# Graph convolution, routed expert FFN, relational basis layer, and binned FFN

A Trainium2 kernel in raw Bass, and a series of changes to it. Each change is traced through the code, then its result is given.

The kernel runs a graph convolution, a routed expert layer in windows of 64 token slots, a relational layer built from basis matrices, and a final layer that picks a weight by bin. Experts go two to a pair and four pairs to a round: the first and last rounds are written out and the middle ones run in a `Fori` on Scalar, Vector and Tensor. Scalar copies fp32 operands into a high part (`whi`, `xg`, `hiT`, `yy`, `zz`), Vector or Pool subtracts to get the low part, and Tensor multiplies the parts into the eight banks of `ps`. Bank 5 holds the transposed one-hots of each pair and, once, the edge sums that Vector copies out for Pool's scatter into `table`. Every order between engines comes from counting semaphores such as `s_uhi`, `s_ulo`, `s_uused`, `s_PT` and `s_csps`.

## The inputs

The reference program's inputs, by name, type and shape:

~~~text
x: float32 [256, 512]
src: int32 [4352]
dst: int32 [4352]
edge_type_32: int32 [4352]
edge_weight1: float32 [4352, 1]
L0_gnn_weight: float32 [512, 512]
L0_gnn_bias: float32 [512]
L0_ffn_gate_w: float32 [64, 512]
L0_ffn_gate_b: float32 [64]
L0_ffn_w1: float32 [64, 512, 256]
L0_ffn_w3: float32 [64, 512, 256]
L0_ffn_w2: float32 [64, 256, 512]
L1_gnn_bases: float32 [8, 512, 512]
L1_gnn_w_comp: float32 [32, 8]
L1_gnn_h_bias: float32 [512]
L1_ffn_W: float32 [8, 512, 512]
~~~

## The kernel

This version passes the check below. Parts that the changes do not touch are left out, as marked.

~~~python
import concourse.bass as bass
from concourse import mybir
from contextlib import ExitStack
def build(nc, x, src, dst, etype, ew, w0, bias0, gate_w, gate_b, w1, w3, w2, bases, w_comp, bias1, wf, out):
    fp32, bf16, i32, u32 = mybir.dt.float32, mybir.dt.bfloat16, mybir.dt.int32, mybir.dt.uint32
    f32r = mybir.dt.float32r
    ALU = mybir.AluOpType
    ACT = mybir.ActivationFunctionType
    AX = mybir.AxisListType.X
    P = 128
    N, D = x.shape
    T = N // P
    K = D // P
    EDGES = src.shape[0]
    EC = EDGES // P
    E, _, M = w1.shape
    MC = M // P
    R, B = w_comp.shape
    NBIN = wf.shape[0]
    G, TOPG, TOPK, SCALE = 8, 4, 8, 2.5
    GE = E // G
    EPS = 1e-5
    BINS = [-1.5, -1.0, -0.5, 0.0, 0.5, 1.0, 1.5]
    W = 64
    NRING = 4
    PR = 4
    ROUNDS = E // 2 // PR
    EARLY = 2
    EDGE_ROUND = 1
    U = K * D
    NP = E // 2
    NOVMAX = 32
    NEG, TAKEN = -1.0e30, -3.0e30
    CELLS = N * N
    ROWS = CELLS + P
    table = nc.dram_tensor("cell_table", [ROWS, B], fp32, kind="Internal").ap()
    ctx = ExitStack()
    with ctx:
        def sb(name, shape, dt=fp32):
            return ctx.enter_context(nc.sbuf_tensor(name, shape, dt))
        def sem(name):
            return ctx.enter_context(nc.semaphore(name))
# ... lines 43 to 114 left out
        NH = EC // 2
# ... lines 116 to 151 left out
        PT = fr[:, 3840:4352].rearrange("p (u t s) -> p u t s", u=2, t=T)
# ... lines 153 to 156 left out
        def cells(w, b):
            return w[:, b % 2, U:U + T * N].rearrange("p (t d) -> p t d", t=T)
        hT3 = fr[:, 4096:6144].rearrange("p (h k n) -> p h k n", h=2, k=K)
        def own_slots(blocks):
            return blocks.rearrange("p a (j s) -> p a j s", j=3)[:, :, 0::2, :]
        ps = ctx.enter_context(nc.psum_tensor("ps", [P, 8, 512], fp32))
# ... lines 163 to 208 left out
            def load_unit(slot, e):
                one = bass.ds(e, 1)
                sp.dma_start(raw[:, slot, 0:U // 2], w1[one].rearrange("a (p k) m -> p (a k m)", k=K)).then_inc(s_unit[slot], 16)
                sp.dma_start(raw[:, slot, U // 2:U], w3[one].rearrange("a (p k) m -> p (a k m)", k=K)).then_inc(s_unit[slot], 16)
            def load_two(slot, e):
                sp.dma_start(raw2[:, slot, :], w2[bass.ds(e, 1)].rearrange("a (p k) m -> p (a k m)", k=MC)).then_inc(s_two[slot], 16)
            def load_units(q, slot, free=None):
                for i in range(2):
                    if free is not None:
                        sp.wait_ge(s_ulo, 2 * free + 2 * i + 2)
                    load_unit(slot + i, 2 * q + i)
            def load_twos(q, slot, free=None):
                for i in range(2):
                    if free is not None:
                        sp.wait_ge(s_2lo, free + i + 1)
                    load_two(slot + i, 2 * q + i)
# ... lines 225 to 261 left out
        def _(pool):
            gp = nc.gpsimd
            chain = [0]
            def link(ins):
                chain[0] += 1
                ins.then_inc(s_pool, 1)
                pool.wait_ge(s_pool, chain[0])
# ... lines 269 to 302 left out
            def two_lo(e, b, slot):
                pool.wait_ge(s_2hi, e + 1)
                gp.tensor_tensor(wlo[:, b, U:], raw2[:, slot, :], whi[:, b, U:].bitcast(fp32), ALU.subtract).then_inc(s_2lo, 1)
# ... lines 306 to 314 left out
            def scatter(c, one):
                if not (isinstance(c, int) and c == 0):
                    pool.wait_ge(s_scat, 16 * c)
                gp.tensor_copy(idx_now[:, :], idx[:, one])
                gp.tensor_copy(csum_now[:, :], csum[:, one, :].rearrange("p c b -> p (c b)")).then_inc(s_now, 1)
                pool.wait_ge(s_now, c + 1)
                gp.tensor_tensor(waiter[:, :], spare[:, :], spare[:, :], ALU.add)
                gp.indirect_dma_start(out=table, out_offset=bass.IndirectOffsetOnAxis(ap=idx_now[:, :], axis=0),
                                      in_=csum_now[:, :], in_offset=None, compute_op=ALU.add).then_inc(s_scat, 16)
# ... lines 324 to 350 left out
            for b in range(1, NBIN):
# ... lines 352 to 355 left out
                gp.tensor_tensor(zz[:, b % 2, 1], hT3[:, 1].bitcast(fp32),
                                 mrow[:, b, :].unsqueeze(1).to_broadcast([P, K, N]), ALU.mult).then_inc(s_hml, 1)
        @block.scalar
        def _(act):
# ... lines 360 to 372 left out
            act.wait_ge(s_T0, 1)
            sc.copy(hT[:, :, :], ps[:, 6:8, :].rearrange("p a (k n) -> p (a k) n", k=2)).then_inc(s_T0sb, 1)
            act.wait_ge(s_gT, 1)
            sc.copy(gT[:, :, :], ps[:, 4, 0:K * E].rearrange("p (k e) -> p k e", k=K)).then_inc(s_gTsb, 1)
            for t in range(T):
                act.wait_ge(s_y0, t + 1)
                sc.copy(y0[:, t, :], ps[:, t, :]).then_inc(s_y0sb, 1)
            act.wait_ge(s_zeroset, 1)
            tz = table.rearrange("(p r) b -> p (r b)", p=P)
# ... lines 382 to 384 left out
            for e in range(2):
                act.wait_ge(s_unit[e], 32)
                for half in range(2):
                    c = slice(half * U // 2, (half + 1) * U // 2)
                    sc.copy(whi[:, e, c], raw[:, e, c]).then_inc(s_uhi, 1)
            for g in range((EC + 3) // 4):
                n = min(4, EC - 4 * g)
                act.wait_ge(s_keyrow, g + 1)
                sc.copy(areg[:, g * 512:g * 512 + n * P], ps[:, g % 2, 0:n * P]).then_inc(s_keyrow_sb, 1)
            act.wait_ge(s_h1, 1)
            sc.copy(hb[:, 0], h[:, :, :]).then_inc(s_h1st, 1)
            act.wait_ge(s_hT, 1)
            sc.copy(hT[:, 0:2, :], ps[:, 2, :].rearrange("p (k n) -> p k n", k=2)).then_inc(s_hTsb, 1)
            act.wait_ge(s_logit, 1)
            sc.activation(scores[:, :, :], ps[:, 4, 0:T * E].rearrange("p (t e) -> p t e", t=T),
                          ACT.Sigmoid).then_inc(s_score, 1)
            act.wait_ge(s_rest, 1)
            sc.copy(hb[:, 1], h_r).then_inc(s_h1st, 1)
            act.wait_ge(s_rest, 2)
            sc.copy(hb[:, 2], h_r).then_inc(s_hb, 1)
            def early(p, n):
                return isinstance(p, int) and p < n
            def times(e, slot):
                return e // NRING + 1 if isinstance(e, int) else (e - slot) // NRING + 1
            def unit_hi(e, b, slot, fill, half):
                if half == 0:
                    act.wait_ge(s_unit[slot], 32 * (fill + 1))
                    if not early(e, 2):
                        act.wait_ge(s_uused, e - 1)
                c = slice(half * U // 2, (half + 1) * U // 2)
                sc.copy(whi[:, b, c], raw[:, slot, c]).then_inc(s_uhi, 1)
            def two_hi(e, b, slot, fill):
                act.wait_ge(s_two[slot], 16 * (fill + 1))
                if not early(e, 2):
                    act.wait_ge(s_used, e - 1)
                sc.copy(whi[:, b, U:], raw2[:, slot, :]).then_inc(s_2hi, 1)
            def gathered_hi(p, u):
                act.wait_ge(s_xgp, p + 1)
                sc.copy(xg[:, u, :, 0::3, :], ps[:, 0, :].rearrange("p (k i s) -> p k i s", k=K, i=2)).then_inc(s_xgh, 1)
            def y_hi(p):
                act.wait_ge(s_used, 2 * p + 2)
                sc.copy(yy[:, 0, :], ps[:, 4, :]).then_inc(s_yh, 1)
            def pair(p, j, r, last=False):
                u = j % 2
                at, nxt = 2 * u, 2 * (1 - u)
                fill = r * (PR // 2) + j // 2
                nfill = fill + u
                def cross(i):
                    act.wait_ge(s_uused, 2 * p + i + 1)
                    sc.copy(act13[i * W:(i + 1) * W, :], ps[(1 - i) * W:(2 - i) * W, 2 + i, :]).then_inc(s_cross, 1)
                cross(0)
                if not last:
                    unit_hi(2 * p + 2, 0, nxt, nfill, 0)
                    unit_hi(2 * p + 2, 0, nxt, nfill, 1)
                cross(1)
                if not last:
                    unit_hi(2 * p + 3, 1, nxt + 1, nfill, 0)
                    gathered_hi(p + 1, 1 - u)
                act.wait_ge(s_sum, 2 * p + 2)
                sc.activation(sg, act13[:, 0:M], ACT.Silu).then_inc(s_sg, 1)
                if not last:
                    unit_hi(2 * p + 3, 1, nxt + 1, nfill, 1)
                two_hi(2 * p, 0, at, fill)
                if not early(p, 1):
                    y_hi(p - 1)
                act.wait_ge(s_T, p + 1)
                sc.copy(own_slots(hiT[:, 0]), ps[:, 1, 0:MC * P].rearrange("p (m i s) -> p m i s", m=MC, i=2)).then_inc(s_Th, 1)
                act.wait_ge(s_PTp, p + 1)
                sc.copy(PT[:, u], ps[:, 5, 0:T * P].rearrange("p (t s) -> p t s", t=T)).then_inc(s_PT, 1)
                two_hi(2 * p + 1, 1, at + 1, fill)
            def round_(r, last=False):
                for j in range(PR):
                    pair(r * PR + j, j, r, last and j == PR - 1)
            def cells_hi(b):
                if b >= 2:
                    act.wait_ge(s_zp, b - 1)
                sc.copy(cells(whi, b), atab[:, :, :, b]).then_inc(s_ahi, 1)
            act.wait_ge(s_padded, 1)
            gathered_hi(0, 0)
            sc.activation(sg[:, 0:1], ones[:, 0:1], ACT.Silu)
            round_(0)
            with act.Fori(1, ROUNDS - 1) as r:
                round_(r)
            round_(ROUNDS - 1, last=True)
            def unit_hi_late(e):
                for half in range(2):
                    unit_hi(e, e % 2, e % NRING, e // NRING, half)
            unit_hi_late(E)
            y_hi(NP - 1)
            unit_hi_late(E + 1)
            act.wait_ge(s_ovtab, 1)
            nov = act.value_load(ov_i[0:1, NOVMAX:NOVMAX + 1], min_val=0, max_val=NOVMAX - 1)
            act.wait_ge(s_comb, NP)
            with act.If(nov > 0):
                with act.Fori(0, nov) as v:
                    act.wait_ge(o_xgp, v + 1)
                    sc.copy(xw, ps[:, 0, 0:K * W].rearrange("p (k s) -> p k s", k=K)).then_inc(o_xg, 1)
                    sc.copy(PTw[0:W, :], ps[0:W, 5, 0:T * P]).then_inc(o_PT, 1)
                    act.wait_ge(o_up, v + 1)
                    sc.activation(sg[0:W, :], ps[0:W, 2, 0:M], ACT.Silu).then_inc(o_silu, 1)
                    act.wait_ge(o_T, v + 1)
                    sc.copy(hw, ps[:, 1, 0:MC * P].rearrange("p (m s) -> p m s", m=MC)[:, :, 0:W]).then_inc(o_Tc, 1)
            def split_next(b):
                if b + 2 < B + NBIN:
                    unit_hi_late(E + b + 2)
            act.wait_ge(s_atab, 16)
            cells_hi(0)
            cells_hi(1)
            for t in range(T):
                act.wait_ge(s_h2, t + 1)
                sc.copy(h2s[:, 0, t], h[:, t, :]).then_inc(s_h2hi, 1)
            def links_hi(b):
                act.wait_ge(s_zp, b + 1)
                if b >= 2:
                    act.wait_ge(s_uused, E + b - 1)
                sc.copy(zz[:, b % 2, 0], ps[:, 2 * (b % 2):2 * (b % 2) + 2, :].rearrange("p a (k n) -> p (a k) n", k=2)).then_inc(s_zhi, 1)
            links_hi(0)
            for b in range(B):
                if b + 1 < B:
                    links_hi(b + 1)
                if b + 2 < B:
                    cells_hi(b + 2)
                split_next(b)
            act.wait_ge(s_h3T, 1)
            sc.copy(hT3[:, 0], ps[:, 4:6, :].rearrange("p a (k n) -> p (a k) n", k=2)).then_inc(s_h3Tsb, 1)
            for g in range(1, NBIN // 2):
                act.wait_ge(s_mrow, 2 * g + 2)
                sc.copy(mrow[:, 2 * g:2 * g + 2, :], ps[:, g, :].rearrange("p (b n) -> p b n", b=2)).then_inc(s_mrow_sb, 1)
            for b in range(B, B + NBIN):
                split_next(b)
        @block.vector
        def _(dve):
            v_ = nc.vector
            chain = [0]
            def link(ins):
                chain[0] += 1
                ins.then_inc(s_dve, 1)
                dve.wait_ge(s_dve, chain[0])
            def unit_lo(e, b, slot, half):
                c = slice(half * U // 2, (half + 1) * U // 2)
                dve.wait_ge(s_uhi, 2 * e + half + 1)
                v_.tensor_tensor(wlo[:, b, c], raw[:, slot, c], whi[:, b, c].bitcast(fp32), ALU.subtract).then_inc(s_ulo, 1)
            def rsqrt(out_, in_, add):
                link(v_.tensor_scalar(nw_v[:, :], in_, add, None, ALU.add))
                link(v_.tensor_scalar(nw_i[:, :], nw_v[:, :].bitcast(i32), 1, None, ALU.logical_shift_right))
                link(v_.tensor_scalar(out_.bitcast(i32), nw_i[:, :], -1.0, float(0x5F3759DF), ALU.mult, ALU.add))
                for _ in range(3):
                    link(v_.scalar_tensor_tensor(out=nw_t[:, :], in0=out_, scalar=-0.5, in1=nw_v[:, :],
                                                 op0=ALU.mult, op1=ALU.mult))
                    link(v_.tensor_tensor(nw_t[:, :], nw_t[:, :], out_, ALU.mult))
                    link(v_.scalar_tensor_tensor(out=out_, in0=nw_t[:, :], scalar=1.5, in1=out_,
                                                 op0=ALU.add, op1=ALU.mult))
            def norm_stats(begun=False):
                for t in range(0 if not begun else T, T):
                    link(v_.bn_stats(stats[:, t, :], xcur[:, t, :]))
                for t in range(T):
                    link(v_.bn_aggr(mv[:, t, :], stats[:, t, :]))
                rsqrt(rstd[:, :], mv[:, :, 1], EPS)
# ... lines 543 to 551 left out
            v_.scalar_tensor_tensor(out=key[:, :], in0=srcf[:, :], scalar=float(N), in1=dstf[:, :],
                                    op0=ALU.mult, op1=ALU.add).then_inc(s_key, 1)
            dve.wait_ge(s_const, 1)
            def onehots(c, one, j, first=False):
                if not first:
                    dve.wait_ge(s_ohread, c - NH + 1)
                v_.tensor_scalar(S1[:, j, :], iota_n[:, :], srcf[:, one], None, ALU.is_equal)
                v_.tensor_scalar(D1[:, j, :], iota_n[:, :], dstf[:, one], None, ALU.is_equal).then_inc(s_onehot, 1)
# ... lines 560 to 586 left out
            for t in range(T):
                v_.tensor_scalar(y0[:, t, :], y0[:, t, :], dinv[:, t:t + 1], None, ALU.mult).then_inc(s_y0d, 1)
            unit_lo(0, 0, 0, 0)
            unit_lo(0, 0, 0, 1)
# ... lines 591 to 604 left out
            v_.tensor_tensor(coef[:, :, :], ps[:, 5, 0:EC * B].rearrange("p (c b) -> p c b", b=B),
                             ew_sb[:, :].unsqueeze(2).to_broadcast([P, EC, B]), ALU.mult).then_inc(s_coef, 1)
            dve.wait_ge(s_score, 1)
            dve.wait_ge(s_gateb, 16)
# ... lines 609 to 643 left out
            link(v_.tensor_scalar(rankm[:, :, :], rankm[:, :, :], -1.0, None, ALU.add))
            def early(p, n):
                return isinstance(p, int) and p < n
            iota_b = iota_w[:, :].unsqueeze(1).to_broadcast([P, 2, W])
            def make_onehots(p, u):
                if not early(p, 2):
                    dve.wait_ge(s_PTp, p - 1)
                for t in range(T):
                    ranks = rankm[:, t, bass.ds(2 * p, 2)].unsqueeze(2).to_broadcast([P, 2, W])
                    last = v_.tensor_tensor(Pb[:, u, t].rearrange("p (i s) -> p i s", i=2), iota_b, ranks, ALU.is_equal)
                last.then_inc(s_P, 1)
# ... lines 655 to 663 left out
            v_.tensor_copy(cnt[:, :], ps[:, 5, T * E:T * E + E]).then_inc(s_sel, 1)
            def two_lo(e, b, slot, done):
                dve.wait_ge(s_2hi, e + 1)
                v_.tensor_tensor(wlo[:, b, U:], raw2[:, slot, :], whi[:, b, U:].bitcast(fp32), ALU.subtract).then_inc(done, 1)
            def gathered_lo(p, u):
                dve.wait_ge(s_xgh, p + 1)
                v_.tensor_tensor(xg[:, u, :, 1:3, :], ps[:, 0, :].rearrange("p (k i s) -> p k i s", k=K, i=2),
                                 xg[:, u, :, 0::3, :].bitcast(fp32), ALU.subtract).then_inc(s_xgl, 1)
            def slot_weights(p):
                dve.wait_ge(s_gsp, p + 1)
                for i in range(2):
                    rows = slice(i * W, (i + 1) * W)
                    last = v_.tensor_reduce(gs[rows, :], ps[rows, 1, MC * P + 3 * i:MC * P + 3 * i + 3], AX, ALU.add)
                last.then_inc(s_gs, 1)
            def y_lo(p):
                dve.wait_ge(s_yh, p + 1)
                v_.tensor_tensor(yy[:, 1, :], ps[:, 4, :], yy[:, 0, :].bitcast(fp32), ALU.subtract).then_inc(s_yl, 1)
            def pair(p, j, last=False, twos=False):
                u = j % 2
                at, nxt = 2 * u, 2 * (1 - u)
                def add_parts(i):
                    dve.wait_ge(s_cross, 2 * p + i + 1)
                    rows = slice(i * W, (i + 1) * W)
                    v_.tensor_tensor(act13[rows, :], act13[rows, :], ps[rows, 2 + i, :], ALU.add).then_inc(s_sum, 1)
                add_parts(0)
                if not last:
                    unit_lo(2 * p + 2, 0, nxt, 0)
                    unit_lo(2 * p + 2, 0, nxt, 1)
                add_parts(1)
                dve.wait_ge(s_gs, p + 1)
                dve.wait_ge(s_sg, p + 1)
                v_.scalar_tensor_tensor(out=hid, in0=act13[:, M:2 * M], scalar=gs[:, 0:1], in1=sg,
                                        op0=ALU.mult, op1=ALU.mult).then_inc(s_hid, 1)
                if not last:
                    gathered_lo(p + 1, 1 - u)
                    unit_lo(2 * p + 3, 1, nxt + 1, 0)
                if twos:
                    two_lo(2 * p, 0, at, s_2last if last else s_2lo)
                if not early(p, 1):
                    y_lo(p - 1)
                dve.wait_ge(s_Th, p + 1)
                v_.tensor_tensor(own_slots(hiT[:, 1]), ps[:, 1, 0:MC * P].rearrange("p (m i s) -> p m i s", m=MC, i=2),
                                 own_slots(hiT[:, 0]).bitcast(fp32), ALU.subtract).then_inc(s_Tl, 1)
                if not last:
                    unit_lo(2 * p + 3, 1, nxt + 1, 1)
                    slot_weights(p + 1)
                if twos:
                    two_lo(2 * p + 1, 1, at + 1, s_2last if last else s_2lo)
            def round_(r, last=False):
                for j in range(PR):
                    p = r * PR + j
                    pair(p, j, last and j == PR - 1, twos=early(p, 2) or (last and j == PR - 1))
                    if not (last and j >= PR - 2):
                        make_onehots(p + 2, j % 2)
            def list_windows():
                dve.wait_ge(s_sel, 2)
                link(v_.tensor_scalar(ovc[:, :], cnt[:, :], float(W), None, ALU.is_gt))
                for q in range(2, N // W):
                    link(v_.scalar_tensor_tensor(out=ovc[:, :], in0=cnt[:, :], scalar=float(W * q), in1=ovc[:, :],
                                                 op0=ALU.is_gt, op1=ALU.add))
                link(v_.tensor_tensor_scan(out=oincl[:, :], data0=ones[:, 0:E], data1=ovc[:, :], initial=0.0,
                                           op0=ALU.mult, op1=ALU.add))
                link(v_.tensor_scalar(osel[:, :], oincl[:, :], pidx[:, 0:1], None, ALU.is_le))
                link(v_.tensor_reduce(ov_e[:, :], osel[:, :], AX, ALU.add))
                link(v_.tensor_tensor(osel[:, :], osel[:, :], ovc[:, :], ALU.mult))
                link(v_.tensor_reduce(ov_m[:, :], osel[:, :], AX, ALU.add))
                link(v_.tensor_tensor(ov_m[:, :], pidx[:, :], ov_m[:, :], ALU.subtract))
                link(v_.tensor_scalar(ov_m[:, :], ov_m[:, :], 1.0, float(W), ALU.add, ALU.mult))
                v_.tensor_scalar(ov_d[:, 0:NOVMAX], ident[:, 0:NOVMAX], ov_e[:, 0:1], None, ALU.mult)
                v_.tensor_scalar(ov_d[:, NOVMAX:], ident[:, 0:NOVMAX], ov_m[:, 0:1], None, ALU.mult).then_inc(s_ovd, 1)
                dve.wait_ge(s_coef, 1)
                link(v_.tensor_copy(coef3[:, :, 0, :], coef[:, :, :]))
                link(v_.tensor_tensor(coef[:, :, :], coef[:, :, :], coef3[:, :, 0, :], ALU.subtract))
                link(v_.tensor_copy(coef3[:, :, 1, :], coef[:, :, :]))
                link(v_.tensor_tensor(coef[:, :, :], coef[:, :, :], coef3[:, :, 1, :], ALU.subtract))
                v_.tensor_copy(coef3[:, :, 2, :], coef[:, :, :]).then_inc(s_ovd, 1)
            slot_weights(0)
            gathered_lo(0, 0)
            list_windows()
            round_(0)
            dve.wait_ge(s_csps, 1)
            v_.tensor_copy(dup[:, :], ps[:, 5, EC * B:EC * (B + 1)])
            v_.tensor_copy(csum[:, :, :], ps[:, 5, 0:EC * B].rearrange("p (c b) -> p c b", b=B)).then_inc(s_cellsum, 1)
            o = EC * (B + 1)
            v_.tensor_copy(ov_i[:, 0:NOVMAX], ps[:, 5, o:o + NOVMAX])
            v_.tensor_copy(ov_k[:, :], ps[:, 5, o + NOVMAX:o + 2 * NOVMAX]).then_inc(o_done, 1)
            v_.tensor_copy(ov_i[:, NOVMAX:NOVMAX + 1], oincl[:, E - 1:E]).then_inc(s_ovtab, 1)
            with dve.Fori(EDGE_ROUND, ROUNDS - 1) as r:
                round_(r)
            round_(ROUNDS - 1, last=True)
            def unit_lo_late(e):
                for half in range(2):
                    unit_lo(e, e % 2, e % NRING, half)
            def cells_lo(b):
                dve.wait_ge(s_ahi, b + 1)
                v_.tensor_tensor(cells(wlo, b), atab[:, :, :, b], cells(whi, b).bitcast(fp32), ALU.subtract).then_inc(s_alo, 1)
            unit_lo_late(E)
            y_lo(NP - 1)
            unit_lo_late(E + 1)
            dve.wait_ge(s_ovtab, 1)
            nov = dve.value_load(ov_i[0:1, NOVMAX:NOVMAX + 1], min_val=0, max_val=NOVMAX - 1)
            dve.wait_ge(s_comb, NP)
            with dve.If(nov > 0):
                with dve.Fori(0, nov) as v:
# ... lines 768 to 777 left out
                    v_.scalar_tensor_tensor(out=hid[0:W, :], in0=ps[0:W, 2, M:2 * M], scalar=gs[0:W, 0:1], in1=sg[0:W, :],
                                            op0=ALU.mult, op1=ALU.mult).then_inc(o_hh, 1)
                    dve.wait_ge(o_down, v + 1)
                    v_.tensor_copy(yw[0:W, :], ps[0:W, 4, :]).then_inc(o_y, 1)
                    dve.wait_ge(o_done, v + 2)
            dve.wait_ge(s_comb, NP)
            for t in range(T):
                link(v_.tensor_tensor(xcur[:, t, :], xcur[:, t, :], ps[:, 6 + t, :], ALU.add))
            norm_stats()
            for t in range(T):
                v_.tensor_scalar(h[:, t, :], xcur[:, t, :], mv[:, t, 0:1], rstd[:, t:t + 1],
                                 ALU.subtract, ALU.mult).then_inc(s_h2, 1)
            for t in range(T):
                dve.wait_ge(s_h2hi, t + 1)
                v_.tensor_tensor(h2s[:, 1, t], h[:, t, :], h2s[:, 0, t].bitcast(fp32), ALU.subtract).then_inc(s_h2lo, 1)
            cells_lo(1)
            dve.wait_ge(s_b1, 16)
# ... lines 795 to 798 left out
            def split_next(b):
                if b + 2 < B + NBIN:
                    unit_lo_late(E + b + 2)
            def links_lo(b):
                dve.wait_ge(s_zhi, b + 1)
                v_.tensor_tensor(zz[:, b % 2, 1], ps[:, 2 * (b % 2):2 * (b % 2) + 2, :].rearrange("p a (k n) -> p (a k) n", k=2),
                                 zz[:, b % 2, 0].bitcast(fp32), ALU.subtract).then_inc(s_zlo, 1)
            links_lo(0)
            for b in range(B):
# ... lines 808 to 818 left out
            for t in range(T):
                v_.tensor_scalar(h[:, t, :], xcur[:, t, :], mv[:, t, 0:1], rstd[:, t:t + 1],
                                 ALU.subtract, ALU.mult).then_inc(s_h3, 1)
            dve.wait_ge(s_h3, T)
            for t in range(T):
                link(v_.tensor_scalar(above[:, t, 1:NBIN], bins[:, 1:NBIN], h[:, t, 0:1], None, ALU.is_lt))
            v_.tensor_tensor(binm[:, :, :], above[:, :, 0:NBIN], above[:, :, 1:NBIN + 1], ALU.subtract).then_inc(s_mb, 1)
            dve.wait_ge(s_mrow, 2)
            v_.tensor_copy(mrow[:, 0:2, :], ps[:, 0, :].rearrange("p (b n) -> p b n", b=2)).then_inc(s_mrow_first, 1)
            def masked(b, part, done):
                if b >= 2:
                    dve.wait_ge(s_mrow_sb, b // 2)
                    dve.wait_ge(s_uused, E + B + b - 1)
                v_.tensor_tensor(zz[:, b % 2, part], hT3[:, part].bitcast(fp32),
                                 mrow[:, b, :].unsqueeze(1).to_broadcast([P, K, N]), ALU.mult).then_inc(done, 1)
            dve.wait_ge(s_mrow_first, 1)
            dve.wait_ge(s_h3Tsb, 1)
            masked(0, 0, s_hm)
            v_.tensor_tensor(hT3[:, 1], ps[:, 4:6, :].rearrange("p a (k n) -> p (a k) n", k=2),
                             hT3[:, 0].bitcast(fp32), ALU.subtract).then_inc(s_h3Tsb, 1)
            dve.wait_ge(s_h3Tsb, 2)
            masked(0, 1, s_hml_first)
            split_next(B - 1)
            for b in range(NBIN):
                if b + 1 < NBIN:
                    masked(b + 1, 0, s_hm)
                split_next(B + b)
            for t in range(T):
                dve.wait_ge(s_bin_out, t + 1)
                v_.tensor_tensor(xcur[:, t, :], xcur[:, t, :], ps[:, 6 + t, :], ALU.add).then_inc(s_fin, 1)
        @block.tensor
        def _(pe):
            mm = nc.tensor.matmul
            tr = nc.tensor.transpose
            def transpose_h(bank, done, ready=None):
                for t in range(T):
                    if ready is not None:
                        pe.wait_ge(ready, t + 1)
                    for k in range(K):
                        o = (k % 2) * N + t * P
                        last = tr(ps[:, bank + k // 2, o:o + P], h[:, t, k::K], ident[:, :])
                last.then_inc(done, 1)
            pe.wait_ge(s_const, 1)
            pe.wait_ge(s_h0, 1)
            transpose_h(6, s_T0)
            def count(c):
                pe.wait_ge(s_onehot, c + 1)
                for t in range(T):
                    last = mm(ps[:, 2 + t, 0:N], S1[:, c % NH, t * P:(t + 1) * P], D1[:, c % NH, :],
                              start=c == 0, stop=c == EC - 1)
                last.then_inc(s_ohread, 1)
# ... lines 870 to 895 left out
            def key_rows(g):
                if g >= 2:
                    pe.wait_ge(s_keyrow_sb, g - 1)
                for c in range(4 * g, min(4 * g + 4, EC)):
                    last = mm(ps[:, g % 2, (c % 4) * P:(c % 4 + 1) * P], key[:, c:c + 1].to_broadcast([P, P]),
                              ident[:, :], start=True, stop=True)
                last.then_inc(s_keyrow, 1)
# ... lines 903 to 906 left out
            for t in range(T):
                for st in range(T):
                    pe.wait_ge(s_y0d, st + 1)
                    last = mm(ps[:, 6 + t, :], adj[:, st, t * P:(t + 1) * P], y0[:, st, :],
                              start=st == 0, stop=st == T - 1)
# ... lines 912 to 917 left out
            pe.wait_ge(s_gTsb, 1)
            for t in range(T):
                for k in range(K):
                    last = mm(ps[:, 4, t * E:(t + 1) * E], hT[:, k, t * P:(t + 1) * P], gT[:, k, :],
                              start=k == 0, stop=k == K - 1)
            last.then_inc(s_logit, 1)
            def keep_clock_up(n):
                for _ in range(n):
                    mm(ps[:, 0, :], identb[:, :], hb[:, 0, 0, :], start=True, stop=True)
            pe.wait_ge(s_keyrow_sb, (EC + 3) // 4)
            pe.wait_ge(s_h1st, 1)
            keep_clock_up(24)
            pe.wait_ge(s_sel, 1)
            pe.wait_ge(s_coef, 1)
            mm(ps[:, 5, 0:E], before[:, :], sel[:, 0, :], start=True, stop=True)
            mm(ps[:, 5, E:2 * E], before[:, :], sel[:, 1, :], start=True, stop=False)
            mm(ps[:, 5, E:2 * E], ones[:, :], sel[:, 0, :], start=False, stop=True)
            mm(ps[:, 5, 2 * E:3 * E], ones[:, :], sel[:, 0, :], start=True, stop=False)
            mm(ps[:, 5, 2 * E:3 * E], ones[:, :], sel[:, 1, :], start=False, stop=True).then_inc(s_rank, 1)
            def split_product(out_, pairs, n, start=True, stop=True):
                for k in range(n):
                    (xh, xl), (wh, wl) = pairs(k)
                    mm(out_, xh, wh, start=start and k == 0, stop=False, skip_group_check=True)
                    mm(out_, xh, wl, start=False, stop=False, skip_group_check=True)
                    last = mm(out_, xl, wh, start=False, stop=stop and k == n - 1, skip_group_check=True)
                return last
            def gather(p, u):
                pe.wait_ge(s_P, p + 1)
                for k in range(K):
                    for i in range(3):
                        for t in range(T):
                            last = mm(ps[:, 0, k * P:(k + 1) * P], hb[:, i, t, k::K], Pb[:, u, t, :],
                                      start=i == 0 and t == 0, stop=i == 2 and t == T - 1)
                last.then_inc(s_xgp, 1)
            def weights(p, u):
                for t in range(T):
                    last = mm(ps[:, 1, MC * P:MC * P + 6], Pb[:, u, t, :],
                              gwb[:, t, bass.ds(2 * p, 2), :].rearrange("p e i -> p (e i)"),
                              start=t == 0, stop=t == T - 1, skip_group_check=True)
                last.then_inc(s_gsp, 1)
            def units(b, half, c):
                return [w[:, b, 0:U].rearrange("p (a k m) -> p a k m", a=2, k=K)[:, :, c, :] for w in (whi, wlo)]
            def up(p, u, i):
                pe.wait_ge(s_ulo, 2 * (2 * p + i) + 2)
                for k in range(K):
                    tokens = xg[:, u, k, 2 * i:2 * i + 2, :].rearrange("p q s -> p (q s)")
                    for part, w in enumerate(units(i, 0, k)):
                        last = mm(ps[:, 2 + i, :], tokens, w, start=k == 0 and part == 0, stop=k == K - 1 and part == 1)
                last.then_inc(s_uused, 1)
            def down(p, i):
                if isinstance(p, int) and p == NP - 1:
                    pe.wait_ge(s_2last, i + 1)
                else:
                    pe.wait_ge(s_2lo, 2 * p + i + 1)
                cols = slice(i * W, i * W + P)
                split_product(ps[:, 4, :], lambda m: ([hiT[:, h_, m, cols] for h_ in range(2)],
                                                      [w[:, i, U + m * D:U + (m + 1) * D] for w in (whi, wlo)]),
                              MC, start=i == 0, stop=i == 1).then_inc(s_used, 1)
            def combine(p, u, start):
                pe.wait_ge(s_yl, p + 1)
                pe.wait_ge(s_PT, p + 1)
                for t in range(T):
                    for h_ in range(2):
                        last = mm(ps[:, 6 + t, :], PT[:, u, t, :], yy[:, h_, :], start=start and h_ == 0, stop=True,
                                  skip_group_check=True)
                last.then_inc(s_comb, 1)
            def round_(r, last=False):
                for j in range(PR):
                    p = r * PR + j
                    u = j % 2
                    first = isinstance(p, int) and p == 0
                    more = not (last and j == PR - 1)
                    pe.wait_ge(s_xgl, p + 1)
                    up(p, u, 0)
                    if not (isinstance(p, int) and p < 2):
                        combine(p - 2, u, isinstance(p, int) and p == 2)
                    up(p, u, 1)
                    if more:
                        gather(p + 1, 1 - u)
                    if not first:
                        pe.wait_ge(s_Tl, p)
                        down(p - 1, 0)
                        down(p - 1, 1)
                    pe.wait_ge(s_hid, p + 1)
                    if more:
                        weights(p + 1, 1 - u)
                    for m in range(MC):
                        last_t = tr(ps[:, 1, m * P:(m + 1) * P], hid[:, m::MC], ident[:, :])
                    last_t.then_inc(s_T, 1)
                    if not first:
                        pe.wait_ge(s_PT, p)
                    for t in range(T):
                        last_t = mm(ps[:, 5, t * P:(t + 1) * P], Pb[:, u, t, :], identb[:, :], start=True, stop=True)
                    last_t.then_inc(s_PTp, 1)
            pe.wait_ge(s_hb, 1)
            gather(0, 0)
            pe.wait_ge(s_route, 1)
            weights(0, 0)
            pe.wait_ge(s_const, 2)
            pe.wait_ge(s_sel, 2)
            round_(0)
            pe.wait_ge(s_eq, 1)
            pe.wait_ge(s_ovd, 2)
            pe.wait_ge(s_PT, PR * EDGE_ROUND)
            for c in range(EC):
                for i in range(3):
                    last = mm(ps[:, 5, c * B:(c + 1) * B], eq[:, c, :], coef3[:, c, i, :], start=i == 0, stop=i == 2)
            for c in range(EC):
                last = mm(ps[:, 5, EC * B + c:EC * B + c + 1], eqb[:, c, :], onesb[:, :], start=True, stop=True)
            o = EC * (B + 1)
            mm(ps[:, 5, o:o + 2 * NOVMAX], ones[:, :], ov_d[:, :], start=True, stop=True).then_inc(s_csps, 1)
            pe.wait_ge(s_cellsum, 1)
            pe.wait_ge(o_done, 1)
            with pe.Fori(EDGE_ROUND, ROUNDS - 1) as r:
                round_(r)
            round_(ROUNDS - 1, last=True)
            combine(NP - 2, NP % 2, False)
            pe.wait_ge(s_Tl, NP)
            down(NP - 1, 0)
            down(NP - 1, 1)
            combine(NP - 1, (NP - 1) % 2, False)
            pe.wait_ge(s_ovtab, 1)
            nov = pe.value_load(ov_i[0:1, NOVMAX:NOVMAX + 1], min_val=0, max_val=NOVMAX - 1)
            with pe.If(nov > 0):
                with pe.Fori(0, nov) as v:
# ... lines 1043 to 1071 left out
                    for t in range(T):
                        last = mm(ps[:, 6 + t, :], PTw[0:W, t * P:(t + 1) * P], yw[0:W, :], start=False, stop=True,
                                  skip_group_check=True)
                    last.then_inc(o_done, 1)
            def unit_parts(e, k):
                return [w[:, e % 2, k * D:(k + 1) * D] for w in (whi, wlo)]
            keep_clock_up(30)
            def z_place(b, k):
                return ps[:, 2 * (b % 2) + k // 2, (k % 2) * N:(k % 2 + 1) * N]
            def first_links_product():
                pe.wait_ge(s_ahi, 1)
                pe.wait_ge(s_alo_first, 1)
                for st in range(T):
                    pe.wait_ge(s_h2hi, st + 1)
                    for k in range(K):
                        for w in (whi, wlo):
                            mm(z_place(0, k), h2s[:, 0, st, k::K], cells(w, 0)[:, st, :], start=st == 0 and w is whi and k % 2 == 0,
                               stop=False, skip_group_check=True)
                for st in range(T):
                    pe.wait_ge(s_h2lo, st + 1)
                    for k in range(K):
                        last = mm(z_place(0, k), h2s[:, 1, st, k::K], cells(whi, 0)[:, st, :], start=False,
                                  stop=st == T - 1, skip_group_check=True)
                last.then_inc(s_zp, 1)
            def links_product(b):
                if b >= 1:
                    pe.wait_ge(s_alo, b)
                if b >= 2:
                    pe.wait_ge(s_zlo, b - 1)
                for k in range(K):
                    last = split_product(z_place(b, k), lambda st: ([h2s[:, h_, st, k::K] for h_ in range(2)],
                                                                    [cells(w, b)[:, st, :] for w in (whi, wlo)]), T)
                last.then_inc(s_zp, 1)
            first_links_product()
            for b in range(B):
# ... lines 1107 to 1114 left out
                    if b == B - 1:
                        last.then_inc(s_rel_out, 1)
                if b < B - 1:
                    last.then_inc(s_uused, 1)
                else:
                    mm(ps[:, 0, 0:1], identb[:, :], onesb[:, :], start=True, stop=True).then_inc(s_uused, 1)
            keep_clock_up(20)
            transpose_h(4, s_h3T, ready=s_h3)
            pe.wait_ge(s_mb, 1)
            for b in range(NBIN):
                for t in range(T):
                    last = mm(ps[:, b // 2, (b % 2) * N + t * P:(b % 2) * N + (t + 1) * P],
                              binm[:, t, b:b + 1].to_broadcast([P, P]), identb[:, :], start=True, stop=True)
                last.then_inc(s_mrow, 1)
            pe.wait_ge(s_hm, 1)
            pe.wait_ge(s_ulo, 2 * (E + B) + 2)
            for t in range(T):
                for k in range(K):
                    for i, w in enumerate(unit_parts(0, k)):
                        mm(ps[:, 6 + t, :], zz[:, 0, 0, k, t * P:(t + 1) * P], w, start=k == 0 and i == 0, stop=False,
                           skip_group_check=True)
            pe.wait_ge(s_hml_first, 1)
            for t in range(T):
                for k in range(K):
                    last = mm(ps[:, 6 + t, :], zz[:, 0, 1, k, t * P:(t + 1) * P], unit_parts(0, k)[0], start=False,
                              stop=False, skip_group_check=True)
            last.then_inc(s_uused, 1)
            for b in range(1, NBIN):
                pe.wait_ge(s_hm, b + 1)
                pe.wait_ge(s_hml, b)
                pe.wait_ge(s_ulo, 2 * (E + B + b) + 2)
# ... lines 1146 to 1151 left out
                if b < NBIN - 1:
                    last.then_inc(s_uused, 1)
_INS = ["x", "src", "dst", "edge_type_32", "edge_weight1", "L0_gnn_weight", "L0_gnn_bias", "L0_ffn_gate_w",
        "L0_ffn_gate_b", "L0_ffn_w1", "L0_ffn_w3", "L0_ffn_w2", "L1_gnn_bases", "L1_gnn_w_comp",
        "L1_gnn_h_bias", "L1_ffn_W"]
def kernel(**inputs):
# ... lines 1158 to 1163 left out
    for name in _INS:
        a = _np.ascontiguousarray(inputs[name])
        arrays[f"in_{name}_dram"] = a
        args.append(nc.dram_tensor(f"in_{name}_dram", a.shape, _mybir.dt.from_np(a.dtype), kind="ExternalInput").ap())
    n, d = arrays["in_x_dram"].shape
    res = nc.dram_tensor("out_0_dram", (n, d), _mybir.dt.float32, kind="ExternalOutput").ap()
# ... lines 1170 to 1173 left out
~~~

## The check

Each version is built for the chip and then run in the instruction-level simulator with its race detector on. The run must end, and the outputs must be finite and agree with the reference within bounds. A version can fail by a data race (a PSUM bank conflict among them), a semaphore race, a deadlock, NaN or inf, wrong values, a read of memory that it has not written, or a refusal by the build. The simulator fills memory that was never written with NaN and refuses most reads of bytes that still belong to an earlier tile.

## Change 1, to the kernel above

~~~diff
--- before.py
+++ after.py
@@ -678,6 +678,14 @@
             def y_lo(p):
                 dve.wait_ge(s_yh, p + 1)
                 v_.tensor_tensor(yy[:, 1, :], ps[:, 4, :], yy[:, 0, :].bitcast(fp32), ALU.subtract).then_inc(s_yl, 1)
+            def edge_sums_out():
+                dve.wait_ge(s_csps, 1)
+                v_.tensor_copy(dup[:, :], ps[:, 5, EC * B:EC * (B + 1)])
+                v_.tensor_copy(csum[:, :, :], ps[:, 5, 0:EC * B].rearrange("p (c b) -> p c b", b=B)).then_inc(s_cellsum, 1)
+                o = EC * (B + 1)
+                v_.tensor_copy(ov_i[:, 0:NOVMAX], ps[:, 5, o:o + NOVMAX])
+                v_.tensor_copy(ov_k[:, :], ps[:, 5, o + NOVMAX:o + 2 * NOVMAX]).then_inc(o_done, 1)
+                v_.tensor_copy(ov_i[:, NOVMAX:NOVMAX + 1], oincl[:, E - 1:E]).then_inc(s_ovtab, 1)
             def pair(p, j, last=False, twos=False):
                 u = j % 2
                 at, nxt = 2 * u, 2 * (1 - u)
@@ -688,8 +696,12 @@
                 add_parts(0)
                 if not last:
                     unit_lo(2 * p + 2, 0, nxt, 0)
+                if early(p, 1):
+                    add_parts(1)
+                if not last:
                     unit_lo(2 * p + 2, 0, nxt, 1)
-                add_parts(1)
+                if not early(p, 1):
+                    add_parts(1)
                 dve.wait_ge(s_gs, p + 1)
                 dve.wait_ge(s_sg, p + 1)
                 v_.scalar_tensor_tensor(out=hid, in0=act13[:, M:2 * M], scalar=gs[:, 0:1], in1=sg,
@@ -699,6 +711,8 @@
                     unit_lo(2 * p + 3, 1, nxt + 1, 0)
                 if twos:
                     two_lo(2 * p, 0, at, s_2last if last else s_2lo)
+                if isinstance(p, int) and p == PR * EDGE_ROUND - 1:
+                    edge_sums_out()
                 if not early(p, 1):
                     y_lo(p - 1)
                 dve.wait_ge(s_Th, p + 1)
@@ -741,13 +755,6 @@
             gathered_lo(0, 0)
             list_windows()
             round_(0)
-            dve.wait_ge(s_csps, 1)
-            v_.tensor_copy(dup[:, :], ps[:, 5, EC * B:EC * (B + 1)])
-            v_.tensor_copy(csum[:, :, :], ps[:, 5, 0:EC * B].rearrange("p (c b) -> p c b", b=B)).then_inc(s_cellsum, 1)
-            o = EC * (B + 1)
-            v_.tensor_copy(ov_i[:, 0:NOVMAX], ps[:, 5, o:o + NOVMAX])
-            v_.tensor_copy(ov_k[:, :], ps[:, 5, o + NOVMAX:o + 2 * NOVMAX]).then_inc(o_done, 1)
-            v_.tensor_copy(ov_i[:, NOVMAX:NOVMAX + 1], oincl[:, E - 1:E]).then_inc(s_ovtab, 1)
             with dve.Fori(EDGE_ROUND, ROUNDS - 1) as r:
                 round_(r)
             round_(ROUNDS - 1, last=True)
@@ -981,10 +988,22 @@
                         last = mm(ps[:, 6 + t, :], PT[:, u, t, :], yy[:, h_, :], start=start and h_ == 0, stop=True,
                                   skip_group_check=True)
                 last.then_inc(s_comb, 1)
+            def edge_sums():
+                pe.wait_ge(s_eq, 1)
+                pe.wait_ge(s_ovd, 2)
+                pe.wait_ge(s_PT, PR * EDGE_ROUND - 1)
+                for c in range(EC):
+                    for i in range(3):
+                        last = mm(ps[:, 5, c * B:(c + 1) * B], eq[:, c, :], coef3[:, c, i, :], start=i == 0, stop=i == 2)
+                for c in range(EC):
+                    last = mm(ps[:, 5, EC * B + c:EC * B + c + 1], eqb[:, c, :], onesb[:, :], start=True, stop=True)
+                o = EC * (B + 1)
+                mm(ps[:, 5, o:o + 2 * NOVMAX], ones[:, :], ov_d[:, :], start=True, stop=True).then_inc(s_csps, 1)
             def round_(r, last=False):
                 for j in range(PR):
                     p = r * PR + j
                     u = j % 2
+                    edges_now = isinstance(p, int) and p == PR * EDGE_ROUND - 1
                     first = isinstance(p, int) and p == 0
                     more = not (last and j == PR - 1)
                     pe.wait_ge(s_xgl, p + 1)
@@ -994,6 +1013,8 @@
                     up(p, u, 1)
                     if more:
                         gather(p + 1, 1 - u)
+                    if edges_now:
+                        edge_sums()
                     if not first:
                         pe.wait_ge(s_Tl, p)
                         down(p - 1, 0)
~~~

The change moves Vector's copies of the edge sums into the last pair of the first round, adds a Tensor `edge_sums` there beside the existing block, and reorders `add_parts(1)` in the first pair. Two things are to be checked: whether each write to `ps[:, 5]` waits until `edge_sums_out` has read the earlier contents, and whether `s_cross` and `s_ulo` still let every engine advance in that pair.

The first round ends with `p = 3`, where `edge_sums` fills `ps[:, 5]` and raises `s_csps` to 1. Vector raises `s_hid` to 4 first and reads bank 5 four times afterwards, in `edge_sums_out`; only `s_cellsum` and `o_done` mark those reads. Tensor's waits after `edge_sums` are `s_Tl` at 3 (Vector's pair 2), `s_2lo` at 5 and 6 (Pool's `two_lo`), `s_hid` at 4 and `s_PT` at 3 (Scalar's pair 2). It then writes the `identb` products into `ps[:, 5, t * P:(t + 1) * P]`. Nothing places this after the copies into `csum` or `ov_k`. The Trainium skill's page "PSUM — Partial Sum Buffer" makes a Tensor write beside a Vector read of one bank a collision, whatever the columns. The old block also rewrites bank 5 ahead of its own two waits, but later on Tensor's queue.

In pair 0, `add_parts(1)` needs `s_cross` at 2. Scalar's `cross(1)` needs `s_uused` at 2, and `up` for `i = 1` needs `s_ulo` at 4, from units 0 and 1. The delayed half of unit 2 is in none of these, so that pair advances.

Verdict: it fails with a data race.

Result: the version failed with a data race.

~~~text
PsumBankConflict: PSUM bank conflict (core 0): PE WRITE(ps) and the earlier DVE READ(ps) both use PSUM bank 5, partitions 0-31, and nothing orders them: the earlier instruction is DVE instruction #268 and engine PE is only synchronized with DVE instructions through #262. Two engines may not access one 2048-byte PSUM bank within the same 32-partition quadrant at the same time, reads included and whether or not their bytes overlap (here partitions 0-127 on DVE and 0-127 on PE): the bank is one single-ported RAM per partition and the hardware does not arbitrate. On trn2 the NEFF runs to completion and NRT reports TRAINIUM_NC_ERROR_TYPE_PSUM_COLLISION (NRT_EXEC_COMPLETED_WITH_ERR, code 1004), a colliding read can return corrupted data and a colliding Activation or DVE write is mostly dropped; measured for every pairing of a PE write, an Activation read or write and a DVE read or write in one block, clean across quadrants and across banks. Order the two with a semaphore wait, or put them on different banks. (neuron-cc's scheduler fences such pairs, in a pass concourse does not run; Tile serializes the accesses to each PSUM bank.)
[cut]
~~~

## Change 2, to the kernel above

~~~diff
--- before.py
+++ after.py
@@ -461,7 +461,6 @@
                 sc.copy(cells(whi, b), atab[:, :, :, b]).then_inc(s_ahi, 1)
             act.wait_ge(s_padded, 1)
             gathered_hi(0, 0)
-            sc.activation(sg[:, 0:1], ones[:, 0:1], ACT.Silu)
             round_(0)
             with act.Fori(1, ROUNDS - 1) as r:
                 round_(r)
@@ -713,6 +712,8 @@
                 for j in range(PR):
                     p = r * PR + j
                     pair(p, j, last and j == PR - 1, twos=early(p, 2) or (last and j == PR - 1))
+                    if isinstance(p, int) and p == 1:
+                        list_windows()
                     if not (last and j >= PR - 2):
                         make_onehots(p + 2, j % 2)
             def list_windows():
@@ -739,7 +740,6 @@
                 v_.tensor_copy(coef3[:, :, 2, :], coef[:, :, :]).then_inc(s_ovd, 1)
             slot_weights(0)
             gathered_lo(0, 0)
-            list_windows()
             round_(0)
             dve.wait_ge(s_csps, 1)
             v_.tensor_copy(dup[:, :], ps[:, 5, EC * B:EC * (B + 1)])
@@ -837,11 +837,17 @@
             v_.tensor_tensor(hT3[:, 1], ps[:, 4:6, :].rearrange("p a (k n) -> p (a k) n", k=2),
                              hT3[:, 0].bitcast(fp32), ALU.subtract).then_inc(s_h3Tsb, 1)
             dve.wait_ge(s_h3Tsb, 2)
-            masked(0, 1, s_hml_first)
+            def masked(b, eng, ns, part, done):
+                eng.wait_ge(s_mrow_sb, b // 2 + 1)
+                if b >= 2:
+                    eng.wait_ge(s_uused, E + B + b - 1)
+                ns.tensor_tensor(zz[:, b % 2, part], hT3[:, part].bitcast(fp32),
+                                 mrow[:, b, :].unsqueeze(1).to_broadcast([P, K, N]), ALU.mult).then_inc(done, 1)
+            masked(0, dve, v_, 0, s_hm)
             split_next(B - 1)
             for b in range(NBIN):
                 if b + 1 < NBIN:
-                    masked(b + 1, 0, s_hm)
+                    masked(b + 1, dve, v_, 0, s_hm)
                 split_next(B + b)
             for t in range(T):
                 dve.wait_ge(s_bin_out, t + 1)
@@ -921,12 +927,6 @@
                     last = mm(ps[:, 4, t * E:(t + 1) * E], hT[:, k, t * P:(t + 1) * P], gT[:, k, :],
                               start=k == 0, stop=k == K - 1)
             last.then_inc(s_logit, 1)
-            def keep_clock_up(n):
-                for _ in range(n):
-                    mm(ps[:, 0, :], identb[:, :], hb[:, 0, 0, :], start=True, stop=True)
-            pe.wait_ge(s_keyrow_sb, (EC + 3) // 4)
-            pe.wait_ge(s_h1st, 1)
-            keep_clock_up(24)
             pe.wait_ge(s_sel, 1)
             pe.wait_ge(s_coef, 1)
             mm(ps[:, 5, 0:E], before[:, :], sel[:, 0, :], start=True, stop=True)
@@ -1075,7 +1075,6 @@
                     last.then_inc(o_done, 1)
             def unit_parts(e, k):
                 return [w[:, e % 2, k * D:(k + 1) * D] for w in (whi, wlo)]
-            keep_clock_up(30)
             def z_place(b, k):
                 return ps[:, 2 * (b % 2) + k // 2, (k % 2) * N:(k % 2 + 1) * N]
             def first_links_product():
@@ -1118,7 +1117,6 @@
                     last.then_inc(s_uused, 1)
                 else:
                     mm(ps[:, 0, 0:1], identb[:, :], onesb[:, :], start=True, stop=True).then_inc(s_uused, 1)
-            keep_clock_up(20)
             transpose_h(4, s_h3T, ready=s_h3)
             pe.wait_ge(s_mb, 1)
             for b in range(NBIN):
~~~

The change drops the warm-up activation and `keep_clock_up` matmuls, calls `list_windows` after the second pair, and replaces the late `masked` calls with a version taking the engine. Two things are to be checked: whether `s_mrow_sb` reaches `b // 2 + 1` for every `b` that `masked` waits on, and whether `s_hml_first` is raised once `zz[:, 0, 1]` is written.

Scalar's `for g in range(1, NBIN // 2)` raises `s_mrow_sb` `NBIN // 2 - 1` times: three for the eight bins that seven `BINS` bound. The new `masked` asks for `b // 2 + 1`, which is 4 at bins 6 and 7, one more than the loop gives. For `s_hml_first`, the diff deletes `masked(0, 1, s_hml_first)`, the call that wrote `zz[:, 0, 1]` and raised it; the replacement passes part 0 and `s_hm`.

That replacement breaks sooner. The kept `masked(0, 0, s_hm)` has written `zz[:, 0, 0]` and raised `s_hm` to 1, which sends Tensor past `pe.wait_ge(s_hm, 1)` into the bin 0 matmuls that read it. The second write of `zz[:, 0, 0]` waits for `s_mrow_sb` at 1, Scalar's copy after `s_mrow` reaches 4, a count Tensor raises before those matmuls. With `b` at 0 there is no `s_uused` wait, so Vector's write is unordered against Tensor's reads.

The same product is stored again, so this rewrite alone would not change the values stored there. Both shortfalls above are met later on their queues.

Verdict: it fails with a data race.

Result: the version failed with a data race.

~~~text
RaceCondition: Single-core race (core 0)
WRITE(split_arena) without proper synchronization with prior op READ(split_arena) which is PE instruction #2823, but this WRITE is only synchronized with PE instructions through #2813.
Prior Instruction I-4366 :  PE Matmult out=[dt.float32@ps_set+3072:[[4096, 128], [1, 512]]] in=[dt.float32r@wlo_set:[[6144, 128], [1, 512]], dt.float32r@split_arena_set:[[6144, 128], [1, 128]]] start_tensor_calc=False stop_tensor_calc=False tile_size=(128, 128) tile_position=(0, 0) 
Current Instruction I-2302 : DVE TensorTensor wait:S[mask_rows_copied]>=1 out=[dt.float32r@split_arena_set:[[6144, 128], [1, 1024]]] in=[dt.float32@split_arena_set+4096:[[6144, 128], [1, 1024]], dt.float32@extra_set:[[4352, 128], [0, 4], [1, 256]]] op=AluOpType.mult  update:S[masked_made]++1
~~~

## Change 3, to the kernel above

~~~diff
--- before.py
+++ after.py
@@ -472,6 +472,9 @@
             unit_hi_late(E)
             y_hi(NP - 1)
             unit_hi_late(E + 1)
+            act.wait_ge(s_atab, 16)
+            act.wait_ge(s_used, E)
+            cells_hi(1)
             act.wait_ge(s_ovtab, 1)
             nov = act.value_load(ov_i[0:1, NOVMAX:NOVMAX + 1], min_val=0, max_val=NOVMAX - 1)
             act.wait_ge(s_comb, NP)
@@ -487,12 +490,8 @@
             def split_next(b):
                 if b + 2 < B + NBIN:
                     unit_hi_late(E + b + 2)
-            act.wait_ge(s_atab, 16)
-            cells_hi(0)
-            cells_hi(1)
-            for t in range(T):
-                act.wait_ge(s_h2, t + 1)
-                sc.copy(h2s[:, 0, t], h[:, t, :]).then_inc(s_h2hi, 1)
+            act.wait_ge(s_h2, 1)
+            sc.copy(h2s[:, 0], h[:, :, :]).then_inc(s_h2hi, 1)
             def links_hi(b):
                 act.wait_ge(s_zp, b + 1)
                 if b >= 2:
@@ -507,7 +506,7 @@
                 split_next(b)
             act.wait_ge(s_h3T, 1)
             sc.copy(hT3[:, 0], ps[:, 4:6, :].rearrange("p a (k n) -> p (a k) n", k=2)).then_inc(s_h3Tsb, 1)
-            for g in range(1, NBIN // 2):
+            for g in range(NBIN // 2):
                 act.wait_ge(s_mrow, 2 * g + 2)
                 sc.copy(mrow[:, 2 * g:2 * g + 2, :], ps[:, g, :].rearrange("p (b n) -> p b n", b=2)).then_inc(s_mrow_sb, 1)
             for b in range(B, B + NBIN):
~~~

The change moves Scalar's `cells_hi(1)` before the overflow windows, drops its `cells_hi(0)`, copies `h` into `h2s` in one instruction, and starts the `mrow` copies at group 0. Two things are to be checked: whether `cells(whi, 0)` is written before `first_links_product` reads it, and whether the single copy into `h2s` follows all writes of `h` and satisfies every `s_h2hi` wait.

`cells(whi, 0)` is `whi[:, 0, U:U + T * N]`. The diff removes `cells_hi(0)`, which copied basis 0 of `atab` there, while the moved `cells_hi(1)` raises `s_ahi` to 1. So `pe.wait_ge(s_ahi, 1)` in `first_links_product` is satisfied by the other slot, and slot 0 lacks its cells. Before its first matmul on that slot, however, Tensor also waits for `s_h2hi` at 1, so the copy raising `s_h2hi` is met first.

`PT` spans 512 columns as 2 by T by 128, so T is 2. Vector writes `h[:, 0, :]` and `h[:, 1, :]` in two instructions, each raising `s_h2` by 1. Scalar's `sc.copy(h2s[:, 0], h[:, :, :])` reads both halves behind `act.wait_ge(s_h2, 1)`, which the first write alone satisfies. The second write and the read of `h[:, 1, :]` therefore have no order: a data race.

The copy also raises `s_h2hi` once, while Vector's `dve.wait_ge(s_h2hi, t + 1)` and Tensor's wait at `st = 1` both ask for 2. Those stalls come after the race.

Verdict: it fails with a data race.

Result: the version failed with a data race.

~~~text
RaceCondition: Single-core race (core 0)
READ(h) without proper synchronization with prior op WRITE(h) which is DVE instruction #689, but this READ is only synchronized with DVE instructions through #688.
Prior Instruction I-2177 : DVE TensorScalarPtr out=[dt.float32@h_set+512:[[1024, 128], [1, 512]]] in=[dt.float32@xcur_set+512:[[1024, 128], [1, 512]], dt.float32@mv_set+2:[[4, 128], [1, 1]], dt.float32@rstd_set+1:[[2, 128], [1, 1]]] op0=AluOpType.subtract reverse0=False op1=AluOpType.mult reverse1=False apply_transpose=False is_tensor_scalar_addr=False is_scalar_tensor_tensor=False is_tensor_tensor_scan=False negate_second_output=False  update:S[h2_made]++1
[cut]
~~~

## Change 4, to the kernel above

~~~diff
--- before.py
+++ after.py
@@ -461,7 +461,6 @@
                 sc.copy(cells(whi, b), atab[:, :, :, b]).then_inc(s_ahi, 1)
             act.wait_ge(s_padded, 1)
             gathered_hi(0, 0)
-            sc.activation(sg[:, 0:1], ones[:, 0:1], ACT.Silu)
             round_(0)
             with act.Fori(1, ROUNDS - 1) as r:
                 round_(r)
@@ -713,6 +712,8 @@
                 for j in range(PR):
                     p = r * PR + j
                     pair(p, j, last and j == PR - 1, twos=early(p, 2) or (last and j == PR - 1))
+                    if isinstance(p, int) and p == 1:
+                        list_windows()
                     if not (last and j >= PR - 2):
                         make_onehots(p + 2, j % 2)
             def list_windows():
@@ -739,7 +740,6 @@
                 v_.tensor_copy(coef3[:, :, 2, :], coef[:, :, :]).then_inc(s_ovd, 1)
             slot_weights(0)
             gathered_lo(0, 0)
-            list_windows()
             round_(0)
             dve.wait_ge(s_csps, 1)
             v_.tensor_copy(dup[:, :], ps[:, 5, EC * B:EC * (B + 1)])
@@ -921,12 +921,6 @@
                     last = mm(ps[:, 4, t * E:(t + 1) * E], hT[:, k, t * P:(t + 1) * P], gT[:, k, :],
                               start=k == 0, stop=k == K - 1)
             last.then_inc(s_logit, 1)
-            def keep_clock_up(n):
-                for _ in range(n):
-                    mm(ps[:, 0, :], identb[:, :], hb[:, 0, 0, :], start=True, stop=True)
-            pe.wait_ge(s_keyrow_sb, (EC + 3) // 4)
-            pe.wait_ge(s_h1st, 1)
-            keep_clock_up(24)
             pe.wait_ge(s_sel, 1)
             pe.wait_ge(s_coef, 1)
             mm(ps[:, 5, 0:E], before[:, :], sel[:, 0, :], start=True, stop=True)
@@ -1075,7 +1069,6 @@
                     last.then_inc(o_done, 1)
             def unit_parts(e, k):
                 return [w[:, e % 2, k * D:(k + 1) * D] for w in (whi, wlo)]
-            keep_clock_up(30)
             def z_place(b, k):
                 return ps[:, 2 * (b % 2) + k // 2, (k % 2) * N:(k % 2 + 1) * N]
             def first_links_product():
@@ -1085,7 +1078,7 @@
                     pe.wait_ge(s_h2hi, st + 1)
                     for k in range(K):
                         for w in (whi, wlo):
-                            mm(z_place(0, k), h2s[:, 0, st, k::K], cells(w, 0)[:, st, :], start=st == 0 and w is whi and k % 2 == 0,
+                            mm(z_place(0, k), h2s[:, 0, st, k::K], cells(w, 0)[:, st, :], start=st == 0 and w is whi,
                                stop=False, skip_group_check=True)
                 for st in range(T):
                     pe.wait_ge(s_h2lo, st + 1)
@@ -1118,7 +1111,6 @@
                     last.then_inc(s_uused, 1)
                 else:
                     mm(ps[:, 0, 0:1], identb[:, :], onesb[:, :], start=True, stop=True).then_inc(s_uused, 1)
-            keep_clock_up(20)
             transpose_h(4, s_h3T, ready=s_h3)
             pe.wait_ge(s_mb, 1)
             for b in range(NBIN):
~~~

The change removes the warm-up activation and `keep_clock_up` matmuls, calls `list_windows` after the second pair, and sets `start` in `first_links_product` for every `k` at the first `st`. Two things are to be checked: whether `list_windows` raises `s_ovd` in time for the edge sums, and whether each `z_place(0, k)` keeps its partial sum while the other `k` in its bank starts.

`list_windows` waits for `s_sel` at 2 and `s_coef` at 1. Tensor passes waits for both counts before `round_(0)`, and Vector's pair 1 needs `s_cross`, which follows Tensor's `up` in that round, so both counts stand when the call comes. It raises `s_ovd` twice, and Tensor asks for 2 after `round_(0)`, so the edge sums wait for it and no circle forms.

`z_place(0, k)` puts k = 0 and 1 in columns 0–255 and 256–511 of bank 0, and k = 2 and 3 likewise in bank 1. At `st = 0`, k = 0 starts and adds its `wlo` product; then k = 1 issues its `whi` matmul with `start` true. By the Trainium skill's page "PSUM — Partial Sum Buffer", such a matmul clears the written bits of the whole 2 KiB bank over its quadrants and leaves the data.

At `st = 1`, the k = 0 `whi` matmul has `start` false, finds its bits clear and overwrites. Both high-part products of `st = 0` are lost for k = 0, and by the same steps for k = 2. Basis 0 then carries wrong sums into the output.

Verdict: it gives wrong values.

Result: the version gave wrong values.

~~~text
output 0 (256, 512): relative error 7.994e-02 (under 2e-2 is asked for); farthest at (104, 404): 1.3792529106140137 for -2.674622058868408
~~~

## Change 5, to the kernel above

~~~diff
--- before.py
+++ after.py
@@ -461,7 +461,6 @@
                 sc.copy(cells(whi, b), atab[:, :, :, b]).then_inc(s_ahi, 1)
             act.wait_ge(s_padded, 1)
             gathered_hi(0, 0)
-            sc.activation(sg[:, 0:1], ones[:, 0:1], ACT.Silu)
             round_(0)
             with act.Fori(1, ROUNDS - 1) as r:
                 round_(r)
@@ -713,6 +712,8 @@
                 for j in range(PR):
                     p = r * PR + j
                     pair(p, j, last and j == PR - 1, twos=early(p, 2) or (last and j == PR - 1))
+                    if isinstance(p, int) and p == 1:
+                        list_windows()
                     if not (last and j >= PR - 2):
                         make_onehots(p + 2, j % 2)
             def list_windows():
@@ -739,7 +740,6 @@
                 v_.tensor_copy(coef3[:, :, 2, :], coef[:, :, :]).then_inc(s_ovd, 1)
             slot_weights(0)
             gathered_lo(0, 0)
-            list_windows()
             round_(0)
             dve.wait_ge(s_csps, 1)
             v_.tensor_copy(dup[:, :], ps[:, 5, EC * B:EC * (B + 1)])
@@ -921,12 +921,6 @@
                     last = mm(ps[:, 4, t * E:(t + 1) * E], hT[:, k, t * P:(t + 1) * P], gT[:, k, :],
                               start=k == 0, stop=k == K - 1)
             last.then_inc(s_logit, 1)
-            def keep_clock_up(n):
-                for _ in range(n):
-                    mm(ps[:, 0, :], identb[:, :], hb[:, 0, 0, :], start=True, stop=True)
-            pe.wait_ge(s_keyrow_sb, (EC + 3) // 4)
-            pe.wait_ge(s_h1st, 1)
-            keep_clock_up(24)
             pe.wait_ge(s_sel, 1)
             pe.wait_ge(s_coef, 1)
             mm(ps[:, 5, 0:E], before[:, :], sel[:, 0, :], start=True, stop=True)
@@ -1075,7 +1069,6 @@
                     last.then_inc(o_done, 1)
             def unit_parts(e, k):
                 return [w[:, e % 2, k * D:(k + 1) * D] for w in (whi, wlo)]
-            keep_clock_up(30)
             def z_place(b, k):
                 return ps[:, 2 * (b % 2) + k // 2, (k % 2) * N:(k % 2 + 1) * N]
             def first_links_product():
@@ -1118,7 +1111,6 @@
                     last.then_inc(s_uused, 1)
                 else:
                     mm(ps[:, 0, 0:1], identb[:, :], onesb[:, :], start=True, stop=True).then_inc(s_uused, 1)
-            keep_clock_up(20)
             transpose_h(4, s_h3T, ready=s_h3)
             pe.wait_ge(s_mb, 1)
             for b in range(NBIN):
~~~

The change removes the warm-up activation and the `keep_clock_up` matmuls with their two waits, and calls `list_windows` after the second pair instead of before the first round. Two things are to be checked: whether Tensor's next writes to `ps[:, 0]` and `ps[:, 1]` still follow Scalar's key-row copies, and whether `list_windows` at its new place raises `s_ovd` before the edge sums without a circular wait.

The deleted lines held Tensor at `s_keyrow_sb` and `s_h1st` before it overwrote bank 0. After them Tensor writes only `ps[:, 5]` until `pe.wait_ge(s_hb, 1)`; next come `gather(0, 0)` into bank 0 and `weights(0, 0)` into bank 1. `s_hb` is raised by `sc.copy(hb[:, 2], h_r)`, which stands after every key-row copy on Scalar. The Trainium skill's page "PSUM — Partial Sum Buffer" gives ScalarE a strict FIFO queue with increments on completion, so both banks have been read by then. The deleted matmuls raise nothing, and the deleted activation wrote one column of `sg` that pair 0 writes in full.

`list_windows` now runs once, at the integer `p == 1`. Its waits, `s_sel` at 2 and `s_coef` at 1, are counts Tensor itself passed before `round_(0)`, and Vector's pair 1 already consumed `s_cross`, which follows `up` in that round. The call therefore waits on no later Tensor work. It raises `s_ovd` to 2; Tensor asks for 2 only after `round_(0)`, so the edge sums follow `coef3` and `ov_d`.

Verdict: it passes the check.

Result: the version passed the check.
